# A change to a kernel

A Trainium2 kernel in raw Bass. Each change is traced through the code before it is run; then its result is given, and at the end why.

## The inputs

From the reference program:

~~~python
kernel_name = 'mk_gnn_resnorm_d2_gnn_r64_6af5fe'
~~~

The reference program's inputs, by name, type and shape:

~~~text
x: float32 [512, 128]
src: int32 [16896]
dst: int32 [16896]
edge_type_3: int32 [16896]
edge_weight: float32 [16896]
L0_gnn_conv1_wih: float32 [512, 128]
L0_gnn_conv1_whh: float32 [512, 128]
L0_gnn_conv1_bih: float32 [512]
L0_gnn_conv1_bhh: float32 [512]
L0_gnn_conv1_wl: float32 [128, 128]
L0_gnn_conv1_bl: float32 [128]
L0_gnn_conv1_wr: float32 [128, 128]
L0_gnn_conv2_wih: float32 [512, 128]
L0_gnn_conv2_whh: float32 [512, 128]
L0_gnn_conv2_bih: float32 [512]
L0_gnn_conv2_bhh: float32 [512]
L0_gnn_conv2_wl: float32 [128, 128]
L0_gnn_conv2_bl: float32 [128]
L0_gnn_conv2_wr: float32 [128, 128]
L1_gnn_weight: float32 [3, 128, 128]
~~~

## The kernel

This version passes the check below. Parts that the changes do not touch are left out, as marked.

~~~python
from contextlib import ExitStack
import numpy as np
import concourse.bass as bass
from concourse import mybir
F32 = mybir.dt.float32
F16 = mybir.dt.float16
I32 = mybir.dt.int32
ACT = mybir.ActivationFunctionType
ALU = mybir.AluOpType
P = 128
H_SCALE = 2.0 ** 8
W_SCALE = 2.0 ** 7
G_SCALE = H_SCALE * W_SCALE
X_SCALE = 2.0 ** 4
WX_SCALE = G_SCALE / X_SCALE
EPS = 1e-5
# ... lines 17 to 23 stand in the diff
                  bias_columns, bias_rows, turned_wih, turned_whh, turned_lin, bl, rgcn_w, out):
    N, C = x.shape
    E = src.shape[0]
    T = E // N
    NR = rgcn_w.shape[0]
# ... lines 29 to 40 stand in the diff
        return MODES[l][t] in "XP"
    def x_turn(l, t):
        return from_x.index((l, t))
    def x_slot(l, t, k):
        return by_x.index((l, t)) % XDEEP * K + k
    def x_fills(l, t):
        return by_x.index((l, t)) // XDEEP + 1
    def row_slot(l, t, k):
        return by_rows.index((l, t)) % DEEP * K + k
    def row_fills(l, t):
        return by_rows.index((l, t)) // DEEP + 1
    TILES = E // P
    NM = 12
    GR = NM // 2
# ... lines 55 to 62 left out
    GT = TILES - PT
    PICK_BLOCKS = (0, 5, 9, BLOCKS)
    PICK_PIECES = (3, 4, 1)
# ... lines 66 to 72 stand in the diff
    msg_rows = msg_table.rearrange("n (r c) -> (n r) c", c=C)
    code_table = nc.dram_tensor("code_table", (PT, P), F16, kind="Internal").ap()
    with ExitStack() as ctx:
        early, recurrent_only = ctx.enter_context(ExitStack()), ctx.enter_context(ExitStack())
        def sb_early(name, shape, dt):
            return early.enter_context(nc.sbuf_tensor(name, shape, dt))
        def sb_recurrent(name, shape, dt):
            return recurrent_only.enter_context(nc.sbuf_tensor(name, shape, dt))
        def sb(name, shape, dt):
            return ctx.enter_context(nc.sbuf_tensor(name, shape, dt))
        def sem(name):
            return ctx.enter_context(nc.semaphore(name))
        def pair(name):
            return [sem(f"{name}_{h}") for h in range(2)]
        gates = ctx.enter_context(nc.psum_tensor("gates", [P, 2, 2, 2 * HN], F32))
        work = ctx.enter_context(nc.psum_tensor("work", [P, 4, 512], F32))
        gate_bank = [gates[:, b // 2, b % 2, :] for b in range(4)]
        table_bank = [[gate_bank[2], gate_bank[3], work[:, 2, :], work[:, 3, :]],
                      [gate_bank[0], gate_bank[1], gate_bank[2], work[:, 2, :]]]
# ... lines 92 to 111 stand in the diff
        xg_lo = sb_recurrent("xg_lo", [P, 2, N], F16)
        act_g = sb_recurrent("act_g", [P, 2, HN], F32)
        act_if = sb_recurrent("act_if", [P, 2, 2 * HN], F32)
        act_o = sb_recurrent("act_o", [P, 2, HN], F32)
        tanh_c = sb_recurrent("tanh_c", [P, 2, HN], F32)
        prod_ig = sb_recurrent("prod_ig", [P, 2, HN], F32)
        prod_fc = sb_recurrent("prod_fc", [P, 2, HN], F32)
        cell = sb_recurrent("cell", [P, 2, HN], F32)
        recurrent_only.close()
        last_onehot = sb("pick_onehot2", [P, K, (PT - PE_FIRST[PICK_BLOCKS[2]]) * P], F16)
        msg_lo = sb("msg_lo", [P, AHEAD, GR, C], F16)
        edge_rows = sb("edge_rows", [P, 2, NG, C], F32)
        msg_full = sb("msg_full", [P, 2, GR, C], F32)
        table2_sb = sb("table2_sb", [P, K, NR * C], F32)
        picked = sb("picked", [P, 2, NPE * P], F16)
        x2 = sb("x2", [P, K, C], F32)
        yT = sb("yT", [P, N], F32)
        aggT = sb("aggT", [P, N], F32)
        x_nodes = sb("x_nodes", [P, K, C], F32)
        pick_onehot += [sb("pick_onehot1", [P, K, (PE_FIRST[PICK_BLOCKS[2]] - PE_FIRST[PICK_BLOCKS[1]]) * P], F16), last_onehot]
        bias_parts = sb("bias_parts", [P, 2, G], F16)
        bias_in_cols = sb("bias_in_cols", [P, 2, 2, 4], F32)
        bias_cols = sb("bias_cols", [P, 2, 4], F32)
        bl1_col = sb("bl1_col", [P, 1], F32)
        bl2_col = sb("bl2_col", [P, 1], F32)
        bl2_rows = sb("bl2_rows", [P, C], F32)
        rgcn_sb = sb("rgcn_sb", [P, NR, C], F32)
        src_steps = sb("src_steps", [P, T, K], I32)
        src_edges = sb("src_edges", [P, GT], I32)
        rel_edges = sb("rel_edges", [P, GT], I32)
        msg_index = sb("msg_index", [P, GT], I32)
        src_tiles = sb("src_tiles", [PT, P], I32)
        rel_picked = sb("rel_picked", [P, PT], I32)
        norm_scaled = sb("norm_scaled", [P, PT], F32)
        pick_scale = sb("pick_scale", [P, NR, PT], F32)
        code_tiles = sb("code_tiles", [PT, P], F16)
        dst_edges = sb("dst_edges", [P, TILES], I32)
# ... lines 149 to 152 left out
        ones16 = sb("ones16", [P, P], F16)
        zeros16 = sb("zeros16", [P, 512], F16)
        node_iota_i = sb("node_iota_i", [P, N], I32)
        node_iota = sb("node_iota", [P, N], F16)
        block_iota_i = sb("block_iota_i", [P, K], I32)
        block_iota = sb("block_iota", [P, K], F32)
        xT = sb("xT", [P, N], F32)
        xT_biased = sb("xT_biased", [P, N], F32)
        rgcn_centred = sb("rgcn_centred", [P, NR * C], F32)
        wihT = [sb(f"wihT{l}", [P, G], F32) for l in range(2)]
        whh_hi = [sb(f"whh_hi{l}", [P, G], F16) for l in range(2)]
        whh_lo = [sb(f"whh_lo{l}", [P, G], F16) for l in range(2)]
        linT = sb("linT", [P, 4, C], F32)
        rows = sb("rows", [P, SLOTS, G], F32)
        table_sb = rows[:, 0:K, :]
        x_rows = sb("x_rows", [P, XDEEP * K, C], F32)
        h1_rows = sb("h1_rows", [P, K, C], F32)
        h_full = sb("h_full", [P, 2, HN], F32)
        h_hi = sb("h_hi", [P, 2, HN], F16)
        h_lo = sb("h_lo", [P, 2, HN], F16)
        h1T = sb("h1T", [P, N], F32)
        stats = sb("stats", [P, K, 6], F32)
        mean_var = sb("mean_var", [P, K, 2], F32)
        eps_col = sb("eps_col", [P, 1], F32)
        std = sb("std", [P, K], F32)
        rstd = sb("rstd", [P, K], F32)
        x2_hi = sb("x2_hi", [P, K, C], F16)
        x2_lo = sb("x2_lo", [P, K, C], F16)
        rgcn_hi = sb("rgcn_hi", [P, NR * C], F16)
        rgcn_lo = sb("rgcn_lo", [P, NR * C], F16)
        dst_onehot = [rows[:, s // 2, s % 2 * (G // 2):(s % 2 + 1) * (G // 2)].bitcast(F16) for s in range(2 * NM)]
        code = sb("code", [P, PT * P], F16)
        result = sb("result", [P, K, C], F32)
        x_loaded = sem("x_loaded")
        wih_loaded = [sem(f"wih_loaded{l}") for l in range(2)]
        whh_loaded = [sem(f"whh_loaded{l}") for l in range(2)]
        bias_loaded = sem("bias_loaded")
        src_loaded = sem("src_loaded")
# ... lines 191 to 195 left out
        nodes_loaded = sem("nodes_loaded")
# ... lines 197 to 201 left out
        eps_ready = sem("eps_ready")
        iota_ready = sem("iota_ready")
        edge_ready = sem("edge_ready")
        bias_zeroed = sem("bias_zeroed")
        bias_ready = sem("bias_ready")
        src_rows_loaded = sem("src_rows_loaded")
        onehot_built = sem("onehot_built")
        h1_rows_ready = sem("h1_rows_ready")
        h1_stored = sem("h1_stored")
        src_first_loaded = sem("src_first_loaded")
        rows_turned = sem("rows_turned")
        x_hi_ready = sem("x_hi_ready")
        x_lo_ready = sem("x_lo_ready")
        wih_hi_ready = sem("wih_hi_ready")
        wih_lo_ready = sem("wih_lo_ready")
        x_turned = sem("x_turned")
        x_gathered = [sem(f"x_gathered_{part}") for part in ("hi", "lo")]
        xg_hi_ready = sem("xg_hi_ready")
        xg_lo_ready = sem("xg_lo_ready")
# ... lines 221 to 225 left out
        table_taken = pair("table_taken")
        table_stored = sem("table_stored")
        landed = [sem(f"landed{s}") for s in range(DEEP * K)]
        gates0 = pair("gates0")
        gates1 = pair("gates1")
        gates_o = pair("gates_o")
        if_ready = pair("if_ready")
        g_ready = pair("g_ready")
        o_ready = pair("o_ready")
        ig_ready = pair("ig_ready")
        c_ready = pair("c_ready")
        tanh_ready = pair("tanh_ready")
        h_hi_ready = pair("h_hi_ready")
        h_full_ready = pair("h_full_ready")
        h_lo_ready = pair("h_lo_ready")
# ... lines 241 to 249 left out
        yT_ready = pair("yT_ready")
        msg_projected = sem("msg_projected")
        msg_taken = pair("msg_taken")
# ... lines 253 to 264 left out
        edge_rows_in = [[sem(f"edge_rows_in{b}_{n}") for n in range(NG)] for b in range(2)]
# ... lines 266 to 279 left out
        def edge_column(c, m):
            by_pe, n = tiles_of(c)[m]
            column = PE_FIRST[c] + n if by_pe else PT + pool_first(c) + n
            return slice(column, column + 1)
# ... lines 284 to 291 left out
        product_bank = [gate_bank[0], gate_bank[1], work[:, 0, :], work[:, 2, :], work[:, 3, :], gate_bank[2]]
        def product_banks(c):
            return product_bank if c + 1 < BLOCKS else [*product_bank[:3], gate_bank[2]]
        def relation(c, n, r):
            return product_banks(c)[n][:, r * C:(r + 1) * C]
        def groups():
            return [(k, *group) for k, group in enumerate((c, first, end) for c, ends in enumerate(ENDS)
# ... lines 299 to 301 left out
        def gate_place(t, h, gate):
            if gate == GATE_O and apart(t):
                return o_bank[h]
            b, q = divmod(sum(BANKS, ()).index(gate), 2)
            return gates[:, h, b, q * HN:(q + 1) * HN]
        def steps_apart(l, t):
# ... lines 308 to 313 stand in the diff
        def steps_done(l, t):
            return l * T + t + 1
        def store_half(engine, h):
            engine.wait_ge(result_ready, 2 * (h + 1))
            engine.dma_start(out[h * HN:(h + 1) * HN, :].rearrange("(k p) c -> p k c", p=P),
                             result[:, 2 * h:2 * (h + 1), :]).then_inc(result_stored, 16)
        block = ctx.enter_context(nc.Block())
        @block.sync
        def _(sp):
# ... lines 323 to 329 stand in the diff
                sp.dma_start(bias_in[:, :, :], bias_rows).then_inc(bias_loaded, 16)
            sp.dma_start(whhT[0][:, :], turned_whh[0]).then_inc(whh_loaded[0], 16)
            if 0 in tabled:
                for k in range(K):
                    store_chunk(0, k)
                sp.wait_ge(table_stored, 16 * K)
# ... lines 336 to 344 stand in the diff
            sp.dma_start(bl1_col[:, :], bl[0].rearrange("(p a) -> p a", a=1)).then_inc(bl_loaded, 16)
            sp.dma_start(bl2_col[:, :], bl[1].rearrange("(p a) -> p a", a=1)).then_inc(bl_loaded, 16)
            sp.dma_start(bl2_rows[:, :], bl[1].partition_broadcast(P)).then_inc(bl_loaded, 16)
            sp.dma_start(rgcn_sb[:, :, :], rgcn_w.rearrange("r i o -> i r o")).then_inc(rgcn_loaded, 16)
            sp.dma_start(src_tiles[:, :], src[0:PT * P].rearrange("(t p) -> t p", p=P)).then_inc(edges_loaded, 16)
            for buf, a in ((rel_picked, rel_cols[:, 0:PT]), (src_edges, src_cols[:, PT:]), (rel_edges, rel_cols[:, PT:]),
                           (dst_edges, dst_cols), (norm_edges, norm_cols)):
                sp.dma_start(buf[:, :], a).then_inc(edges_loaded, 16)
            sp.wait_ge(code_computed, 1)
            sp.dma_start(code_table, code_tiles[:, :]).then_inc(code_stored, 16)
            sp.wait_ge(code_stored, 16)
            for c in range(BLOCKS):
                sp.wait_ge(h_full_ready[0], T // 4 + 2 * c)
                sp.dma_start(code[:, PE_FIRST[c] * P:PE_FIRST[c + 1] * P],
                             code_table[PE_FIRST[c]:PE_FIRST[c + 1], :].rearrange("t p -> (t p)").partition_broadcast(P)
                             ).then_inc(code_loaded, 16)
            for h in range(2):
                sp.wait_ge(h1_rows_ready, h + 1)
                sp.dma_start(h1_table[h * HN:(h + 1) * HN, :].rearrange("(k p) c -> p k c", p=P),
                             h1_rows[:, 2 * h:2 * (h + 1), :]).then_inc(h1_stored, 16)
            if 1 in tabled:
                for k in range(K):
                    store_chunk(1, k)
            for k in range(K):
                sp.wait_ge(msg_taken[k % 2], k // 2 + 1)
                sp.dma_start(msg_table[k * P:(k + 1) * P, :], table2_sb[:, k, :]).then_inc(msg_stored, 16)
            store_half(sp, 0)
            sp.wait_ge(result_stored, 32)
        @block.gpsimd
        def _(pool):
# ... lines 375 to 378 left out
            pool.iota(node_iota_i[:, :], pattern=[[1, N]], base=0, channel_multiplier=0).then_inc(iota_ready, 1)
# ... lines 380 to 385 left out
            for l, t in fetched:
                if (l, t) == (0, 2):
                    pool.wait_ge(src_loaded, 16)
                by_x_row = MODES[l][t] == "X"
                if by_x_row:
                    turn = by_x.index((l, t))
                    if turn >= XDEEP:
                        pool.wait_ge(rows_turned, 2 * (turn - XDEEP + 1))
                    if l == 1 and by_x[turn - 1][0] == 0:
                        pool.wait_ge(h1_stored, 32)
                else:
                    turn = by_rows.index((l, t))
                    if turn == 0 or by_rows[turn - 1][0] != l:
                        pool.wait_ge(table_stored, 16 * K * (tabled.index(l) + 1))
                    if turn >= DEEP:
                        pool.wait_ge(gates1[1], steps_done(*by_rows[turn - DEEP]))
                for k in range(K):
                    at = issued.index((l, t, k))
                    if at >= UNDER_WAY:
                        pool.wait_ge(*landing(*issued[at - UNDER_WAY]))
                    target, table = ((x_rows[:, x_slot(l, t, k), :], (x, h1_table)[l]) if by_x_row
                                     else (rows[:, row_slot(l, t, k), :], gate_table[l]))
                    pool.indirect_dma_start(target, None, table, bass.IndirectOffsetOnAxis(src_steps[:, t, k:k + 1], axis=0)
                                            ).then_inc(landing(l, t, k)[0], 16)
            pool.wait_ge(edge_ready, 2)
            pool.wait_ge(msg_stored, 16 * K)
# ... lines 412 to 423 left out
        @block.scalar
        def _(act):
# ... lines 426 to 431 stand in the diff
                act.activation(wih_hi[l][:, :], wihT[l][:, :], ACT.Copy, scale=WX_SCALE).then_inc(wih_hi_ready, 1)
            def high_of_x(half, nodes):
                act.activation(x_hi[:, half, :].rearrange("p k c -> p (k c)"), nodes, ACT.Copy, scale=X_SCALE
                               ).then_inc(x_hi_ready, 1)
            def take_x(l, t):
                i = x_turn(l, t)
                if MODES[l][t] == "X":
# ... lines 439 to 446 stand in the diff
                               scale=X_SCALE).then_inc(xg_hi_ready, 1)
            def table_part(l, k):
                act.wait_ge(projected, tabled.index(l) * K + k + 1)
                act.activation(table_sb[:, k, :], table_bank[l][k], ACT.Copy, scale=G_SCALE).then_inc(table_taken[0], 1)
            high_of_wih(0)
# ... lines 452 to 457 stand in the diff
            act.activation(whh_hi[0][:, :], whhT[0][:, :], ACT.Copy, scale=W_SCALE).then_inc(whh_hi_ready, 1)
            def tanh_of_cell(h, counted):
                act.wait_ge(c_ready[h], counted)
                act.activation(tanh_c[:, h, :], cell[:, h, :], ACT.Tanh).then_inc(tanh_ready[h], 1)
            def high_of_h(h, counted):
                act.wait_ge(h_full_ready[h], counted)
                act.activation(h_hi[:, h, :], h_full[:, h, :], ACT.Copy).then_inc(h_hi_ready[h], 1)
# ... lines 465 to 467 left out
            def biased_i_f(l, h, counted, wanted):
                act.wait_ge(gates0[h], counted)
                for gate in wanted:
                    ins = act.activation(act_if[:, h, gate * HN:(gate + 1) * HN], gates[:, h, 0, gate * HN:(gate + 1) * HN],
                                         ACT.Sigmoid, scale=1 / G_SCALE, bias=bias_cols[:, l, gate:gate + 1])
                ins.then_inc(if_ready[h], 1)
            def gate_g(h, counted, bias):
                act.wait_ge(gates1[h], counted)
                act.activation(act_g[:, h, :], gates[:, h, 1, 0:HN], ACT.Tanh, scale=1 / G_SCALE, bias=bias
# ... lines 477 to 483 left out
            for l in range(2):
                for t in range(T):
                    now = l * T + t + 1
                    bias_g, bias_o = ([bias_cols[:, l, gate:gate + 1] if of_x(l, t) else 0.0 for h in range(2)]
                                      for gate in (GATE_G, GATE_O))
                    if 0 < t < T - 1 and of_x(l, t + 1):
                        take_x(l, t + 1)
                    if l == 0 and 6 <= t < 10:
                        act.wait_ge(lin_loaded, 16)
                        act.activation(linT[:, t - 6, :], lin_in[:, t - 6, :], ACT.Copy,
# ... lines 494 to 496 left out
                    if l == 1 and t == 2:
                        act.activation(rgcn_hi[:, :], rgcn_sb[:, :, :].rearrange("p r c -> p (r c)"), ACT.Copy,
# ... lines 499 to 548 left out
            act.activation(yT[:, 0:HN], turned_bank[0], ACT.Copy).then_inc(yT_ready[0], 1)
# ... lines 550 to 576 left out
            for k, c, first, end in groups():
# ... lines 578 to 598 left out
                act.activation(msg_hi[:, k % AHEAD, 0:end - first, :], msg_full[:, k % 2, 0:end - first, :], ACT.Copy).then_inc(msg_hi_ready, 1)
# ... lines 600 to 602 left out
            for h in range(2):
                act.activation(aggT[:, h * HN:(h + 1) * HN], work[:, 1, h * HN:(h + 1) * HN], ACT.Relu
# ... lines 605 to 611 left out
        def _(dve):
# ... lines 613 to 620 left out
            def low_of_x(half, nodes, counted):
                dve.wait_ge(x_hi_ready, counted)
                dve.scalar_tensor_tensor(x_lo[:, half, :].rearrange("p k c -> p (k c)"), nodes, X_SCALE,
                                         x_hi[:, half, :].rearrange("p k c -> p (k c)"),
                                         op0=ALU.mult, op1=ALU.subtract).then_inc(x_lo_ready, 1)
# ... lines 626 to 629 left out
            def take_x(l, t):
                i = x_turn(l, t)
                if MODES[l][t] == "X":
                    dve.wait_ge(xg_hi_ready, 2 * (i + 1))
# ... lines 634 to 641 stand in the diff
                                         xg_hi[:, 0, h * HN:(h + 1) * HN], op0=ALU.mult, op1=ALU.subtract
# ... lines 643 to 649 stand in the diff
                    if b == K - 1:
                        ins.then_inc(onehot_built, 1)
            def high_of_bias(l):
# ... lines 653 to 655 left out
            def low_of_bias(l):
                dve.wait_ge(bias_ready, 2 * tabled.index(l) + 1)
# ... lines 658 to 668 left out
            def table_part(l, k):
                dve.wait_ge(projected, tabled.index(l) * K + k + 1)
# ... lines 671 to 673 left out
                              ).then_inc(cols_ready, 1)
            if 0 in tabled:
# ... lines 676 to 683 stand in the diff
                first, end = (q * tiles // PICK_PIECES[region] for q in (piece, piece + 1))
                dve.tensor_scalar(pick_onehot[region][:, b, first * P:end * P], code[:, (base + first) * P:(base + end) * P],
                                  block_iota[:, b:b + 1], None, op0=ALU.is_equal).then_inc(pick_onehot_ready, 1)
            def centre_weights():
                dve.wait_ge(mean_ready, 1)
                dve.tensor_tensor(rgcn_centred[:, :], rgcn_sb[:, :, :].rearrange("p r c -> p (r c)"),
                                  work[:, 0, 0:NR * C], ALU.subtract).then_inc(centred_ready, 1)
# ... lines 691 to 704 left out
            def first_cell(h):
                dve.wait_ge(g_ready[h], l * T + 1)
                dve.tensor_tensor(cell[:, h, :], act_if[:, h, 0:HN], act_g[:, h, :], ALU.mult).then_inc(c_ready[h], 1)
            def build_picks(blocks):
                if l == 1:
                    for b in blocks:
                        build_pick(0, b)
            def products(h, now):
                dve.wait_ge(if_ready[h], now)
                dve.tensor_tensor(prod_fc[:, h, :], act_if[:, h, HN:], cell[:, h, :], ALU.mult)
                dve.wait_ge(g_ready[h], now)
                dve.tensor_tensor(prod_ig[:, h, :], act_if[:, h, 0:HN], act_g[:, h, :], ALU.mult
# ... lines 717 to 720 left out
                                  ).then_inc(c_ready[h], 1)
            def before_steps(l):
# ... lines 723 to 732 stand in the diff
                        table_part(1, 1)
                        table_part(1, 2)
# ... lines 735 to 737 left out
            def beside_first_layer(t):
                if t == 4:
                    dve.tensor_copy(node_iota[:, :], node_iota_i[:, :])
                elif t == 5:
                    dve.wait_ge(edges_loaded, 96)
                    dve.tensor_copy(code_tiles[:, :], src_tiles[:, :]).then_inc(code_computed, 1)
                elif t == 6:
                    dve.tensor_copy(dst_f[:, :], dst_edges[:, :]).then_inc(edge_ready, 1)
                elif t == 7:
                    dve.scalar_tensor_tensor(msg_index[:, :], src_edges[:, :], float(NR), rel_edges[:, :],
                                             op0=ALU.mult, op1=ALU.add).then_inc(edge_ready, 1)
                elif t == 10:
                    if 1 in tabled:
                        high_of_bias(1)
# ... lines 752 to 761 stand in the diff
                    dve.tensor_scalar(xT_biased[:, :], xT[:, :], bl2_col[:, :], None, op0=ALU.add
                                      ).then_inc(residual_ready, 1)
                elif t in (19, 20, 22, 32):
                    dve.wait_ge(nodes_loaded, 16)
                    k = (19, 20, 22, 32).index(t)
                    dve.tensor_tensor(x_nodes[:, k, :], x_nodes[:, k, :], bl2_rows[:, :], ALU.add
                                      ).then_inc(residual_ready, 1)
                elif t == 12:
                    high_of_whh(1)
                elif t == 13:
                    low_of_whh(1)
                elif t == 21:
                    low_of_wih(1)
                elif t == 23:
                    dve.tensor_scalar(norm_scaled[:, :], norm_edges[:, 0:PT], 1 / (X_SCALE * W_SCALE), None, op0=ALU.mult
                                      ).then_inc(scales_ready, 1)
                elif 24 <= t < 24 + NR:
# ... lines 779 to 784 stand in the diff
                first_cell(0)
                new_h(0, l * T + 1)
                low_of_h(0, l * (T - 1) + 1)
                first_cell(1)
                high_of_h(1, l * T + 1)
# ... lines 790 to 795 stand in the diff
                    if l == 1 and t in spare[:K * PICK_PIECES[1]]:
                        build_pick(1, spare.index(t))
                    if l == 0:
                        beside_first_layer(t)
# ... lines 800 to 805 stand in the diff
                        build_picks(range(6, 8))
                    elif l == 1 and t == 12:
# ... lines 808 to 819 left out
            steps = [0]
            def link(ins):
                steps[0] += 1
# ... lines 823 to 826 left out
            def aggregate(chunks, counted):
                for n, k in enumerate(chunks):
                    dve.wait_ge(ln, counted + n + 1)
                    link(dve.bn_aggr(mean_var[:, k, :], stats[:, k, :]))
            def deviation(which):
                dve.wait_ge(ln_std, which + 1)
                link(dve.reciprocal(rstd[:, :], std[:, :]))
                dve.wait_ge(ln, steps[0])
# ... lines 835 to 845 left out
            dve.tensor_tensor(yT[:, HN:], turned_bank[1], xT_biased[:, HN:], ALU.add).then_inc(yT_ready[1], 1)
# ... lines 847 to 881 left out
            def build_behind_copies(c, k):
                gathered = GR - PE_TILES[c]
                for m in range(groups()[k][3] - groups()[k][2]):
                    dve.wait_ge(rows_taken, pool_first(c) + gathered + m + 1)
                    build_dst(*groups()[k], slice(m, m + 1))
            for k, c, first, end in groups():
                beside = 3 if first == 0 and 1 < c < BLOCKS - 1 else 0
                if first == 0:
                    adds = relations_of(c)
                    for n, (tile, r) in enumerate(adds):
                        add_relation(c, k, tile, r)
                        m = n + 1 + beside - len(adds)
                        if 0 <= m < beside:
                            build_dst(*groups()[k + 1], slice(m, m + 1))
                if k + 1 < len(groups()) and (first == 0 or c < 2):
                    build_dst(*groups()[k + 1], slice(GR // 2 if k == 0 else beside, None))
# ... lines 898 to 904 left out
            for h in range(2):
                dve.wait_ge(agg_turned, h + 1)
                counted = steps[0]
                count_stats((2 * h, 2 * h + 1))
                aggregate((2 * h, 2 * h + 1), counted)
            for h in range(2):
                dve.wait_ge(ln_std, 2 + h)
                link(dve.reciprocal(rstd[:, 2 * h:2 * h + 2], std[:, 2 * h:2 * h + 2]))
                dve.wait_ge(ln, steps[0])
                normalise(result, result_ready, range(2 * h, 2 * h + 2))
        @block.tensor
        def _(pe):
# ... lines 917 to 922 left out
            def keep_warm(bank, n):
                for _ in range(n):
# ... lines 925 to 936 stand in the diff
                bank = row_bank[x_turn(l, t) % 2]
                for k in range(K):
                    pe.wait_ge(*landing(l, t, k))
                    to = row_bank[k // 2][:, k % 2 * P:(k % 2 + 1) * P] if (l, t) == (0, 0) else bank[:, k * P:(k + 1) * P]
                    mm = pe.transpose(to, x_rows[:, x_slot(l, t, k), :], ident[:, :])
                    if k % 2 == 1:
                        mm.then_inc(rows_turned, 1)
            def opens_bank(t, gate):
                return gate in (GATE_I, GATE_G) or (gate == GATE_O and apart(t))
            def gathered_part(l, t, h, wanted, last=False, opens=True):
                i = x_turn(l, t)
                for gate in wanted:
                    for n, (w, x_part) in enumerate(((wih_hi, xg_hi), (wih_lo, xg_hi), (wih_hi, xg_lo))):
                        mm = pe.matmul(gate_place(t, h, gate), w[l][:, gate * P:(gate + 1) * P],
                                       x_part[:, i % 2, h * HN:(h + 1) * HN], start=(opens and opens_bank(t, gate) and n == 0),
                                       stop=(last and gate == wanted[-1] and n == 2), skip_group_check=True)
                return mm
            def gathered_taken(l, t):
                pe.wait_ge(xg_hi_ready, 2 * (x_turn(l, t) + 1))
                pe.wait_ge(xg_lo_ready, 2 * (x_turn(l, t) + 1))
            def first_gates(l):
                for h in range(2):
                    if l == 0:
                        pe.wait_ge(xg_lo_ready, h + 1)
# ... lines 961 to 985 left out
            for l in range(2):
# ... lines 987 to 993 left out
                def products(t, h, wanted, weights, state, last=False, opens=False):
                    for gate in wanted:
                        for n, w in enumerate(weights):
                            mm = pe.matmul(gate_place(t, h, gate), w[:, gate * P:(gate + 1) * P],
# ... lines 998 to 1036 left out
                for t in range(1, T):
                    input_first, input_second = ((picked_first, picked_second) if of_x(l, t)
                                                 else (gathered_first, gathered_second))
                    input_first(t, 0)
# ... lines 1041 to 1049 stand in the diff
                              skip_group_check=True)
                def sage_node_major(h):
                    pe.wait_ge(h_full_ready[h], T * (l + 1))
                    for k in range(2):
                        mm = pe.matmul(sum_bank[h][:, k * P:(k + 1) * P], h_full[:, h, k * P:(k + 1) * P],
                                       linT[:, 2, :], start=False, stop=(k == 1), skip_group_check=True)
                    mm.then_inc(sage_done, 1)
# ... lines 1057 to 1063 left out
                if l == 0:
# ... lines 1065 to 1073 left out
                    pe.matmul(work[:, 0, 0:NR * C], mean_of_rows[:, :], rgcn_sb[:, :, :].rearrange("p r c -> p (r c)"),
# ... lines 1075 to 1077 left out
                    for h in range(2):
                        pe.matmul(sage_bank[h], linT[:, 1, :], xT[:, h * HN:(h + 1) * HN], start=True, stop=False,
                                  skip_group_check=True)
                    sage_turned(0)
                    def turn_x(h):
                        for n in range(2):
                            k = 2 * h + n
                            mm = pe.transpose(x_bank[h][:, n * P:(n + 1) * P], h1T[:, k * P:(k + 1) * P], ident[:, :])
                        mm.then_inc(x_turned, 1)
# ... lines 1087 to 1091 left out
                    if 1 in tabled:
                        pe.wait_ge(o_ready[1], T)
                        for k in range(K):
# ... lines 1095 to 1102 stand in the diff
                        pe.matmul(sum_bank[k // 2][:, k % 2 * P:(k % 2 + 1) * P], h1T[:, k * P:(k + 1) * P],
                                  linT[:, 3, :], start=(k % 2 == 0), stop=False, skip_group_check=True)
                    pe.wait_ge(residual_ready, K + 1)
                    pe.matmul(turned_bank[0], ident[:, :], xT_biased[:, 0:HN], start=True, stop=False, skip_group_check=True)
                    for k in range(K):
                        pe.matmul(sum_bank[k // 2][:, k % 2 * P:(k % 2 + 1) * P], ident[:, :], x_nodes[:, k, :],
# ... lines 1109 to 1116 left out
            for k in range(K):
                pe.wait_ge(yT_ready[k // 2], 1)
                pe.matmul(gate_bank[k][:, 0:NR * C], yT[:, k * P:(k + 1) * P], rgcn_centred[:, :], start=True, stop=True
                          ).then_inc(msg_projected, 1)
            def pick_bank(c, h, part):
                return work[:, 2 * h + part, :] if c == 0 else gates[:, h, part, :]
            def pick(c):
# ... lines 1124 to 1127 left out
                for h, ends in enumerate(pick_parts(c)):
# ... lines 1129 to 1134 left out
                    for part, x2_part in enumerate((x2_hi, x2_lo)):
                        for k in range(K):
                            if c == 0 and h == 0:
                                pe.wait_ge((x2_hi_ready, x2_lo_ready)[part], 1 + k // 2)
                            mm = pe.matmul(pick_bank(c, h, part)[:, 0:end - first], x2_part[:, k, :], pick_onehot[region][:, k, first:end],
                                           start=(k == 0), stop=(k == K - 1))
                    mm.then_inc(x2_picked, 1)
            table_in_bank = {0: 0, 1: 1, 5: 2}
            def multiply(c):
                for n in range(PE_TILES[c]):
# ... lines 1145 to 1150 left out
                    for i, (part, w) in enumerate(((0, rgcn_hi), (0, rgcn_lo), (1, rgcn_hi))):
                        mm = pe.matmul(product_banks(c)[n][:, 0:NR * C], picked[:, part, n * P:(n + 1) * P], w[:, :],
                                       start=(i == 0), stop=(i == 2))
                    mm.then_inc(multiplied, 1)
# ... lines 1155 to 1159 left out
            def add_messages(k, count, part):
                for m in range(count):
                    mm = pe.matmul(work[:, 1, :], part[:, k % AHEAD, m, :], dst_onehot[k % AHEAD * GR + m], start=False, stop=False,
                                   skip_group_check=True)
                return mm
# ... lines 1165 to 1167 left out
            pe.matmul(work[:, 1, :], zeros16[:, 0:P], zeros16[:, :], start=True, stop=False, skip_group_check=True)
            for k, c, first, end in groups():
# ... lines 1170 to 1174 left out
                elif first == 0:
# ... lines 1176 to 1184 left out
            for h in range(2):
                pe.wait_ge(aggT_ready, h + 1)
                for k in range(2):
                    mm = pe.matmul(sum_bank[h][:, k * P:(k + 1) * P], aggT[:, h * HN + k * P:h * HN + (k + 1) * P],
                                   ident[:, :], start=False, stop=(k == 1), skip_group_check=True)
                mm.then_inc(agg_turned, 1)
_LSTM = ["wih", "whh", "bih", "bhh", "wl", "bl", "wr"]
_INS = (["x", "src", "dst", "edge_type_3", "edge_weight"]
        + [f"L0_gnn_conv{l}_{w}" for l in (1, 2) for w in _LSTM] + ["L1_gnn_weight"])
def lay_out(arrays):
    n, c = arrays["in_x"].shape
    laid = {"turned_x": arrays["in_x"].T}
    for l in range(2):
        for w in ("wih", "whh"):
# ... lines 1199 to 1205 stand in the diff
    laid["bias_rows"] = np.array(biases).reshape(2, 2, -1).transpose(1, 0, 2)
    for name, a in (("src", "src"), ("rel", "edge_type_3"), ("dst", "dst"), ("norm", "edge_weight")):
        laid[f"{name}_cols"] = arrays[f"in_{a}"].reshape(-1, P).T
    return {name: np.ascontiguousarray(a) for name, a in laid.items()}
def kernel(**inputs):
# ... lines 1211 to 1214 left out
    for name in _INS:
        a = np.ascontiguousarray(inputs[name])
        arrays[f"in_{name}"] = a
        aps[name] = nc.dram_tensor(f"in_{name}", a.shape, mybir.dt.from_np(a.dtype), kind="ExternalInput").ap()
    out = nc.dram_tensor("out", inputs["x"].shape, F32, kind="ExternalOutput").ap()
    laid = lay_out(arrays)
    for name, a in laid.items():
        arrays[name] = a
        aps[name] = nc.dram_tensor(name, a.shape, mybir.dt.from_np(a.dtype), kind="ExternalInput").ap()
    bl = [aps[f"L0_gnn_conv{l}_bl"] for l in (1, 2)]
    build_program(nc, aps["x"], aps["src"], aps["edge_type_3"], aps["turned_x"], aps["direct_rows"],
# ... lines 1226 to 1231 left out
~~~

## The check

Each version is built for the chip and then run in the instruction-level simulator with its race detector on. The run must end, and the outputs must be finite and agree with the reference within bounds. A version can fail by a data race, a semaphore race, a deadlock, NaN or inf, wrong values, a read of memory that it has not written, or a refusal by the build. The simulator fills memory that was never written with NaN and refuses most reads of bytes that still belong to an earlier tile.

## Change 1, to the kernel above

~~~diff
--- before.py
+++ after.py
@@ -17,7 +17,7 @@
 LO = 32
 WARM = 18
 STEPS = 33
-MODES = ("XXX" + "GXX" * 10, "PP" + "XGX" * 10 + "X")
+MODES = ("XXP" + "GGGP" * 6 + "G" * 6, "PPP" + "GGGP" * 6 + "G" * 6)
 GATE_I, GATE_F, GATE_G, GATE_O = range(4)
 BANKS = ((GATE_I, GATE_F), (GATE_G, GATE_O))
 def build_program(nc, x, src, rel, turned_x, direct_rows, step_columns, src_cols, rel_cols, dst_cols, norm_cols,
@@ -29,12 +29,13 @@
     K = N // P
     G = 4 * C
     HN = N // 2
-    DEEP, XDEEP = 5, 5
-    PICKED = 2
+    DEEP, XDEEP = 5, 2
     def steps_of(modes):
         return [(l, t) for l in range(2) for t in range(T) if MODES[l][t] in modes]
     by_rows, by_x, from_x = steps_of("G"), steps_of("X"), steps_of("XP")
     fetched = steps_of("GX")
+    by_pick = steps_of("P")
+    PICKED = sorted({t for _, t in by_pick}, key=lambda t: (t < 2, t))
     tabled = [l for l in range(2) if "G" in MODES[l]]
     SLOTS = DEEP * K if by_rows else 12
     def of_x(l, t):
@@ -66,7 +67,7 @@
     AHEAD = 4
     UNDER_WAY, EDGES_UNDER_WAY = 3, 2
     assert C == P and len(PE_TILES) == BLOCKS and N == G and NM <= SLOTS and T == STEPS
-    assert MODES[1][:PICKED] == "P" * PICKED and "P" not in MODES[0] + MODES[1][PICKED:] and MODES[0][:2] == "XX"
+    assert MODES[1][:2] == "PP" and MODES[0][:2] == "XX" and 2 in PICKED
     h1_table = nc.dram_tensor("h1_table", (N, C), F32, kind="Internal").ap()
     gate_table = [nc.dram_tensor(f"gate_table{l}", (N, G), F32, kind="Internal").ap() for l in range(2)]
     msg_table = nc.dram_tensor("msg_table", (N, NR * C), F32, kind="Internal").ap()
@@ -92,20 +93,20 @@
         row_bank = [work[:, 0, :], work[:, 1, :]]
         sage_bank = [work[:, 2, 0:HN], work[:, 1, 0:HN]]
         x_bank = [gate_bank[3][:, 0:HN], work[:, 3, 0:HN]]
-        pick_pair = [(work[:, 0, :], work[:, 1, :]), (gate_bank[3], work[:, 3, :])]
+        pick_pair = {(1, 1): (gate_bank[3], work[:, 3, :])}
         sum_bank = [work[:, b, 0:HN] for b in (3, 2)]
         o_bank = [work[:, b, 0:HN] for b in (2, 3)]
         turned_bank = [work[:, b, 0:HN] for b in (1, 0)]
         whhT = [sb_early(f"whhT{l}", [P, G], F32) for l in range(2)]
         lin_in = sb_early("lin_in", [P, 4, C], F32)
-        src_direct = sb_early("src_direct", [P, PICKED, N], I32)
+        src_direct = sb_early("src_direct", [P, len(PICKED), N], I32)
         bias_in = sb_early("bias_in", [2, 2, G], F32)
         early.close()
         pick_onehot = [sb("pick_onehot0", [P, K, PE_FIRST[PICK_BLOCKS[1]] * P], F16)]
         msg_hi = sb("msg_hi", [P, AHEAD, GR, C], F16)
         wih_hi = [sb_recurrent(f"wih_hi{l}", [P, G], F16) for l in (1, 0)][::-1]
         wih_lo = [sb_recurrent(f"wih_lo{l}", [P, G], F16) for l in range(2)]
-        src_onehot = sb_recurrent("src_onehot", [P, PICKED, K, N], F16)
+        src_onehot = sb_recurrent("src_onehot", [P, len(PICKED), K, N], F16)
         x_hi = sb_recurrent("x_hi", [P, K, C], F16)
         x_lo = sb_recurrent("x_lo", [P, K, C], F16)
         xg_hi = sb_recurrent("xg_hi", [P, 2, N], F16)
@@ -308,6 +309,8 @@
             return sum(apart(u) for u in range(T)) * l + sum(apart(u) for u in range(t + 1))
         def table_owner(k):
             return 0 if k in (0, 3) else 1
+        def picked_to(l, t, part):
+            return pick_pair.get((l, t), (work[:, 0, :], work[:, 1, :]))[part]
         def landing(l, t, k):
             turn = fetched.index((l, t))
             return landed[turn % DEEP * K + k], 16 * (turn // DEEP + 1)
@@ -323,7 +326,10 @@
             def store_chunk(l, k):
                 sp.wait_ge(table_taken[table_owner(k)], tabled.index(l) * (K // 2) + k // 2 + 1)
                 sp.dma_start(gate_table[l][k * P:(k + 1) * P, :], table_sb[:, k, :]).then_inc(table_stored, 16)
+            def load_rows(e):
+                sp.dma_start(src_direct[:, e, :], direct_rows[e, :].partition_broadcast(P)).then_inc(src_rows_loaded, 16)
             sp.dma_start(src_steps[:, 0:2, :], step_columns[:, 0:2, :]).then_inc(src_first_loaded, 16)
+            load_rows(0)
             sp.dma_start(src_steps[:, 2:, :], step_columns[:, 2:, :]).then_inc(src_loaded, 16)
             sp.dma_start(bias_in_cols[:, :, :, :], bias_columns).then_inc(cols_loaded, 16)
             if tabled:
@@ -336,9 +342,8 @@
             else:
                 sp.wait_ge(rows_turned, 4)
                 sp.dma_start(xT[:, :], turned_x).then_inc(x_loaded, 16)
-            sp.dma_start(x_nodes[:, :, :], x.rearrange("(k p) c -> p k c", p=P)).then_inc(nodes_loaded, 16)
-            sp.dma_start(src_direct[:, :, :].rearrange("p e n -> p (e n)"),
-                         direct_rows.rearrange("e n -> (e n)").partition_broadcast(P)).then_inc(src_rows_loaded, 16)
+            for e in range(1, len(PICKED)):
+                load_rows(e)
             sp.dma_start(lin_in[:, :, :], turned_lin).then_inc(lin_loaded, 16)
             sp.dma_start(wihT[1][:, :], turned_wih[1]).then_inc(wih_loaded[1], 16)
             sp.dma_start(whhT[1][:, :], turned_whh[1]).then_inc(whh_loaded[1], 16)
@@ -426,6 +431,7 @@
             act.dma_start(wihT[0][:, :], turned_wih[0]).then_inc(wih_loaded[0], 16)
             if 0 in tabled:
                 act.dma_start(xT[:, :], turned_x).then_inc(x_loaded, 16)
+            act.dma_start(x_nodes[:, :, :], x.rearrange("(k p) c -> p k c", p=P)).then_inc(nodes_loaded, 16)
             act.preload_act_table(ACT.Sigmoid)
             def high_of_wih(l):
                 act.wait_ge(wih_loaded[l], 16)
@@ -439,8 +445,8 @@
                     act.wait_ge(rows_turned, 2 * (by_x.index((l, t)) + 1))
                     act.activation(xg_hi[:, i % 2, :], row_bank[i % 2], ACT.Copy, scale=X_SCALE).then_inc(xg_hi_ready, 2)
                 else:
-                    act.wait_ge(x_gathered[0], t + 1)
-                    act.activation(xg_hi[:, i % 2, :], pick_pair[t][0], ACT.Copy).then_inc(xg_hi_ready, 2)
+                    act.wait_ge(x_gathered[0], by_pick.index((l, t)) + 1)
+                    act.activation(xg_hi[:, i % 2, :], picked_to(l, t, 0), ACT.Copy).then_inc(xg_hi_ready, 2)
             def take_half(h):
                 act.wait_ge(rows_turned, h + 1)
                 act.activation(xg_hi[:, 0, h * HN:(h + 1) * HN], row_bank[h][:, 0:HN], ACT.Copy,
@@ -452,6 +458,8 @@
             if 0 in tabled:
                 table_part(0, 0)
                 table_part(0, 3)
+            act.wait_ge(nodes_loaded, 16)
+            high_of_x(slice(0, K), x_nodes[:, :, :].rearrange("p k c -> p (k c)"))
             take_half(0)
             take_half(1)
             act.wait_ge(whh_loaded[0], 16)
@@ -634,8 +642,8 @@
                     dve.scalar_tensor_tensor(xg_lo[:, i % 2, :], row_bank[i % 2], X_SCALE, xg_hi[:, i % 2, :],
                                              op0=ALU.mult, op1=ALU.subtract).then_inc(xg_lo_ready, 2)
                 else:
-                    dve.wait_ge(x_gathered[1], t + 1)
-                    dve.tensor_copy(xg_lo[:, i % 2, :], pick_pair[t][1]).then_inc(xg_lo_ready, 2)
+                    dve.wait_ge(x_gathered[1], by_pick.index((l, t)) + 1)
+                    dve.tensor_copy(xg_lo[:, i % 2, :], picked_to(l, t, 1)).then_inc(xg_lo_ready, 2)
             def take_half(h):
                 dve.wait_ge(xg_hi_ready, h + 1)
                 dve.scalar_tensor_tensor(xg_lo[:, 0, h * HN:(h + 1) * HN], row_bank[h][:, 0:HN], X_SCALE,
@@ -643,7 +651,7 @@
                                          ).then_inc(xg_lo_ready, 1)
             def build_onehot(e, blocks):
                 dve.wait_ge(iota_ready, 3)
-                dve.wait_ge(src_rows_loaded, 16)
+                dve.wait_ge(src_rows_loaded, 16 * (e + 1))
                 for b in blocks:
                     ins = dve.tensor_scalar(src_onehot[:, e, b, :], src_direct[:, e, :], block_iota[:, b:b + 1], None,
                                             op0=ALU.is_equal)
@@ -676,8 +684,10 @@
                 table_part(0, 1)
                 table_part(0, 2)
             take_half(0)
+            low_of_x(slice(0, K), x_nodes[:, :, :].rearrange("p k c -> p (k c)"), 1)
             take_half(1)
             low_of_whh(0)
+            build_onehot(0, range(0, 2))
             def build_pick(region, n):
                 piece, b = divmod(n, K)
                 base, tiles = PE_FIRST[PICK_BLOCKS[region]], PE_FIRST[PICK_BLOCKS[region + 1]] - PE_FIRST[PICK_BLOCKS[region]]
@@ -723,10 +733,10 @@
                 if l == 1:
                     centre_weights()
                     for h in range(2):
-                        dve.wait_ge(x_hi_ready, h + 1)
+                        dve.wait_ge(x_hi_ready, h + 2)
                         dve.tensor_copy(h1_rows[:, 2 * h:2 * h + 2, :].rearrange("p k c -> p (k c)"), x_bank[h]
                                         ).then_inc(h1_rows_ready, 1)
-                        low_of_x(slice(2 * h, 2 * h + 2), x_bank[h], 1 + h)
+                        low_of_x(slice(2 * h, 2 * h + 2), x_bank[h], 2 + h)
                     if 1 in tabled:
                         if 0 in tabled:
                             dve.wait_ge(table_stored, 16 * K)
@@ -752,10 +762,6 @@
                 elif t == 11:
                     if 1 in tabled:
                         low_of_bias(1)
-                elif 14 <= t < 14 + K:
-                    build_onehot(0, range(t - 14, t - 13))
-                elif 27 <= t < 27 + K:
-                    build_onehot(1, range(t - 27, t - 26))
                 elif t == 18:
                     dve.wait_ge(bl_loaded, 48)
                     dve.wait_ge(x_loaded, 16)
@@ -779,6 +785,7 @@
                     dve.wait_ge(scales_ready, 1)
                     dve.scalar_tensor_tensor(pick_scale[:, t - 24, :], rel_picked[:, :], float(t - 24), norm_scaled[:, :],
                                              op0=ALU.is_equal, op1=ALU.mult).then_inc(scales_ready, 1)
+            onehot_steps = [t for t in range(2, T) if t + 1 not in PICKED][:K * (len(PICKED) - 1)]
             for l in range(2):
                 before_steps(l)
                 build_picks(range(0, 6))
@@ -790,6 +797,7 @@
                 new_h(1, l * T + 1)
                 if l == 0:
                     take_x(0, 1)
+                    build_onehot(0, range(2, K))
                 for t in range(1, T):
                     now, step = l * T + t + 1, l * (T - 1) + t
                     spare = [s for s in range(8, T) if s != 12]
@@ -800,6 +808,9 @@
                     low_of_h(1, step)
                     if t + 1 < T and of_x(l, t + 1):
                         take_x(l, t + 1)
+                    elif l == 0 and t in onehot_steps:
+                        e, b = divmod(onehot_steps.index(t), K)
+                        build_onehot(e + 1, range(b, b + 1))
                     if l == 1 and 4 <= t < 8:
                         build_picks(range(t + 4, t + 5))
                     elif l == 1 and t == 1:
@@ -925,12 +936,13 @@
                     pe.matmul(bank, zeros16[:, 0:P], zeros16[:, :], start=True, stop=True)
             pe.wait_ge(warm_ready, 1)
             keep_warm(work[:, 0, :], WARM)
-            def gather_x(t):
-                pe.wait_ge(onehot_built, t + 1)
+            def gather_x(l, t):
+                e = PICKED.index(t)
+                pe.wait_ge(onehot_built, e + 1)
                 for part, x_part in enumerate((x_hi, x_lo)):
                     for k in range(K):
-                        pe.wait_ge((x_hi_ready, x_lo_ready)[part], 1 + k // 2)
-                        mm = pe.matmul(pick_pair[t][part], x_part[:, k, :], src_onehot[:, t, k, :], start=(k == 0),
+                        pe.wait_ge((x_hi_ready, x_lo_ready)[part], 1 if l == 0 else 2 + k // 2)
+                        mm = pe.matmul(picked_to(l, t, part), x_part[:, k, :], src_onehot[:, e, k, :], start=(k == 0),
                                        stop=(k == K - 1), skip_group_check=True)
                     mm.then_inc(x_gathered[part], 1)
             def turn_rows(l, t):
@@ -1041,9 +1053,14 @@
                     input_second(t, 0)
                     if t + 1 < T and MODES[l][t + 1] == "X":
                         turn_rows(l, t + 1)
+                    elif t + 1 < T and MODES[l][t + 1] == "P":
+                        gather_x(l, t + 1)
                     input_first(t, 1)
-                    input_second(t, 1)
+                    if not of_x(l, t):
+                        input_second(t, 1)
                     recurrent(t, 0, l * (T - 1) + t)
+                    if of_x(l, t):
+                        input_second(t, 1)
                     recurrent(t, 1, l * (T - 1) + t)
                 def linear_turned(h):
                     pe.matmul(turned_bank[h], linT[:, 3, :], h1T[:, h * HN:(h + 1) * HN], start=(h == 1), stop=False,
@@ -1095,8 +1112,8 @@
                             add_bias(1, k, first=True)
                             project(1, h1T, k, last=True).then_inc(projected, 1)
                     pe.wait_ge(centred_ready, 1)
-                    gather_x(0)
-                    gather_x(1)
+                    gather_x(1, 0)
+                    gather_x(1, 1)
                     first_gates(1)
                 else:
                     for k in range(K):
@@ -1199,7 +1216,7 @@
             laid[f"turned_{w}{l}"] = arrays[f"in_L0_gnn_conv{l + 1}_{w}"].T
     laid["turned_lin"] = np.stack([arrays[f"in_L0_gnn_conv{l}_{w}"].T for l in (1, 2) for w in ("wl", "wr")], axis=1)
     steps = arrays["in_src"].reshape(n, -1)
-    laid["direct_rows"] = steps.T[0:2]
+    laid["direct_rows"] = steps.T[sorted({t for m in MODES for t, c in enumerate(m) if c == "P"}, key=lambda t: (t < 2, t))]
     laid["step_columns"] = steps.reshape(n // P, P, -1).transpose(1, 2, 0)
     biases = [[arrays[f"in_L0_gnn_conv{l}_{w}"].reshape(4, P) for w in ("bih", "bhh")] for l in (1, 2)]
     laid["bias_columns"] = np.array(biases).transpose(3, 0, 1, 2)
~~~

### Trace

**Step 1. Hunks in order.**
- `MODES`: new step kinds per layer.
- `XDEEP` 5→2, `by_pick` added, and `PICKED` becomes a sorted list. The assert is changed.
- `pick_pair` becomes a dict. `src_direct` and `src_onehot` grow with `len(PICKED)`.
- `picked_to` chooses between work banks 0/1 and the old second pair.
- sp: `load_rows(e)` issues one DMA per row on `src_rows_loaded`. The `x_nodes` load moves to act.
- act and dve: an `x_hi`/`x_lo` build for layer 0 is added, and counts on `x_hi_ready` shift by one.
- dve: `build_onehot` waits 16*(e+1) and gets new call sites.
- pe: `gather_x(l, t)` is called inside the step loop, and `input_second(t, 1)` moves for some modes.
- `laid["direct_rows"]` uses the same list of steps.

**Step 2. Modes and lists.** Layer 0 is "XXP" + 24 + 6 = 33 characters; layer 1 is also 33. P stands at t = 2, 6, 10, 14, 18, 22, 26 in layer 0, plus 0 and 1 in layer 1. The sort key `(t < 2, t)` gives `PICKED` = [2, 6, 10, 14, 18, 22, 26, 0, 1], nine entries. `direct_rows` uses the same key, so row e matches. The assert holds. `by_x` = [(0,0), (0,1)], which fits XDEEP 2. G steps begin at (0,3).

**Step 3. One-hot schedule.** Entry 0 is built before the steps (blocks 0, 1) and after `take_x(0, 1)` (blocks 2, 3). `onehot_steps` excludes t with t+1 picked: from 2..32, t = 5, 9, 13, 17, 21, 25 go, leaving 25, cut to 4*8 = 32, so 25 steps. That builds entries 1 to 6 (24 blocks) and one block of entry 7. But entries 7 and 8 (t = 0, 1 of layer 1) need eight blocks. Is the filter applied as read? `T` is 33, so range(2, 33) has 31 values, minus 6 is 25. `gather_x(1, 0)` waits `onehot_built` ≥ 8, while only 7 full entries increment it in the printed call sites (entry 0, then 1..6).

**Step 4. Is that count closed elsewhere?** `build_onehot` increments only at `b == K - 1`. Calls in the printed code: (0, range(0,2)), (0, range(2,K)), and the `onehot_steps` branch, guarded by `l == 0`. In the branch, index 23 gives divmod (5, 3), entry 6, block 3. Index 24 gives (6, 0), entry 7, block 0. `t` ends at 32. Thus `onehot_built` reaches 7. The old t = 14.. and 27.. calls are removed. `pe.wait_ge(onehot_built, e + 1)` for (1, 0) has e = 7 and asks for 8. PE blocks before `first_gates(1)`, the layer-1 gates never come, and dve makes no further `build_onehot`. Left-out dve lines (808 to 819) could hold another call, but they are unchanged lines, and the diff's printed calls are complete for removals. Unchanged code with the old two entries made its eight block builds at t = 14..17 and 27..30, both printed, and an unseen extra call would have over-counted. This is a stall on every schedule that reaches layer 1.

**Step 5. Earlier gathers.** Layer 0, t = 2: e = 0, wait 1, built after `take_x(0, 1)`. For t = 6, e = 1 wants blocks at t = 2, 3, 4, 6. `gather_x(0, 6)` is issued by PE at step 5, between `input_first(5, 0)` and the recurrent part of step 5. Entry 1's block 3 has index 3. `onehot_steps` = 2, 3, 4, 6, 7, 8, 10, ... so index 3 is t = 6. On dve, step 6's branch runs after `low_of_h(1, step)` of step 6, which needs step 5's gates. Before that, dve at t = 5 calls `take_x(0, 6)`, which waits `x_gathered[1]` ≥ 2.

**Step 6. That cycle followed.** PE at step 5 waits `onehot_built` ≥ 2. The second increment comes from dve at step 6. dve at step 5 needs `products` and `new_h` from PE's step 5 recurrent products, which are queued behind `gather_x(0, 6)` on PE. TensorE matmuls stay in program order, so nothing passes the wait. The filter `t + 1 not in PICKED` leaves only three slots (2, 3, 4) before step 5, and four blocks are needed. Could t = 1 count? The list starts at 2. So PE waits for dve and dve waits for PE. This closes a cycle already at step 5 of layer 0, unless `N // P` is not 4: N = G = 4*128 = 512, so K = 4.

**Step 7. Index loads.** Pool's `if (l, t) == (0, 2): pool.wait_ge(src_loaded, 16)` never fires, since (0, 2) is P and absent from `fetched`. The gather at (0, 3) reads `src_steps[:, 3, ...]`, written by the DMA on `src_loaded`. It also waits for `table_stored` ≥ 64, from later DMAs on the sp queue. The Trainium skill's DMA page says completion is not FIFO per issuing engine. No printed line waits on `src_loaded`. Pool may issue (0, 3) ahead of PE's step 5, so this possible race lies earlier in time.

**Step 8. `src_rows_loaded`.** Rows 1 to 8 are issued back to back, and the wait for e = 1 is 32. Per the DMA page, two DMAs in flight on one semaphore can fill each other's count. A possible semaphore race, touched at dve step 2.

**Step 9. Memory overlay.** `src_onehot` is now 9*4*512*2 = 36864 bytes (was 8192). From the base of `wih_hi`, the recurrent set is 4096 + 36864 + 2048 + 4096 + 2048 + 4096 + 2048 + 8192 = 63488 bytes. After `recurrent_only.close()`, `x_nodes` follows `last_onehot` (blocks 9 to 11, 14 KiB), `msg_lo` 6 KiB, `edge_rows` (NG KiB, at most 12), `msg_full` 6, `table2_sb` (NR at most 4, 8), `picked` at most 3, and three buffers of 2. That is at most 55 KiB, below 62 KiB. If closing returns space, as the stacks intend, `x_nodes` and `pick_onehot1` lie on live recurrent bytes.

**Step 10. What the overlay does.** `x_nodes` is loaded by an act DMA at the start and read by `low_of_x` on dve. It is read again at t = 19. Its bytes fall among `src_onehot`, `x_hi`, `x_lo`, `xg_hi`, `xg_lo`, `act_g` or `act_if`. Take `xg_hi`: act's `take_half(0)` writes it after `high_of_x` with no wait on dve's `low_of_x` read of `x_nodes`. The exact buffer depends on `PE_TILES` and `NG`, which are left out. For `act_g` or `act_if` there is a conflict with the late t = 19 update, and for a late `src_onehot` entry it is a dve overwrite.

**Step 11. Other places.** `gather_x(0, 2)` writes work 0 and 1 after `input_first(1, 0)` waits for xg of t = 1, which both readers of `row_bank[1]` have signalled. `x_hi_ready` counts 1 then 2, 3 agree with waits 2 + k // 2. `o_bank` is on work 2 and 3, apart from banks 0 and 1.

**Step 12. Weighing.** The step 5 wait cycle between PE and dve holds on every schedule by the printed lines: `onehot_built` has 1 where 2 is asked. The unguarded `src_steps` read, the shared `src_rows_loaded` and the overlay are possible faults and might be reported as races. Two of them occur earlier in time, but depend on how queue order and left-out sizes are treated. A stall is certain, so a hang ranks first, with a data race close behind.

Verdict before the run: it deadlocks (chance of passing: 3 in 100).

### Result

The version failed with a semaphore race.

~~~text
SemaphoreRace: DVE (I-3151) waits for semaphore $123 src_rows_loaded >= 32, which can be met by SP (I-67) (incremented it to 32) and also by SP (I-74) (incremented it to 144): on hardware the wait may pass after either.
~~~

## Trying a fix

Step 8 found it: DVE's `src_rows_loaded >= 32` counts I-67, row 1, yet I-74, row 8 and 144, can meet it. Row 0 needs its own semaphore, the rest a full count. Steps 3 to 7, 9 and 10 name further faults or possible ones, mended here; `DEEP` 4 offsets space.

~~~diff
--- before.py
+++ after.py
@@ -30,5 +30,5 @@
     G = 4 * C
     HN = N // 2
-    DEEP, XDEEP = 5, 2
+    DEEP, XDEEP = 4, 2
     def steps_of(modes):
         return [(l, t) for l in range(2) for t in range(T) if MODES[l][t] in modes]
@@ -105,30 +105,6 @@
         pick_onehot = [sb("pick_onehot0", [P, K, PE_FIRST[PICK_BLOCKS[1]] * P], F16)]
         msg_hi = sb("msg_hi", [P, AHEAD, GR, C], F16)
-        wih_hi = [sb_recurrent(f"wih_hi{l}", [P, G], F16) for l in (1, 0)][::-1]
-        wih_lo = [sb_recurrent(f"wih_lo{l}", [P, G], F16) for l in range(2)]
-        src_onehot = sb_recurrent("src_onehot", [P, len(PICKED), K, N], F16)
-        x_hi = sb_recurrent("x_hi", [P, K, C], F16)
-        x_lo = sb_recurrent("x_lo", [P, K, C], F16)
-        xg_hi = sb_recurrent("xg_hi", [P, 2, N], F16)
-        xg_lo = sb_recurrent("xg_lo", [P, 2, N], F16)
-        act_g = sb_recurrent("act_g", [P, 2, HN], F32)
-        act_if = sb_recurrent("act_if", [P, 2, 2 * HN], F32)
-        act_o = sb_recurrent("act_o", [P, 2, HN], F32)
-        tanh_c = sb_recurrent("tanh_c", [P, 2, HN], F32)
-        prod_ig = sb_recurrent("prod_ig", [P, 2, HN], F32)
-        prod_fc = sb_recurrent("prod_fc", [P, 2, HN], F32)
-        cell = sb_recurrent("cell", [P, 2, HN], F32)
-        recurrent_only.close()
-        last_onehot = sb("pick_onehot2", [P, K, (PT - PE_FIRST[PICK_BLOCKS[2]]) * P], F16)
-        msg_lo = sb("msg_lo", [P, AHEAD, GR, C], F16)
-        edge_rows = sb("edge_rows", [P, 2, NG, C], F32)
-        msg_full = sb("msg_full", [P, 2, GR, C], F32)
-        table2_sb = sb("table2_sb", [P, K, NR * C], F32)
-        picked = sb("picked", [P, 2, NPE * P], F16)
-        x2 = sb("x2", [P, K, C], F32)
-        yT = sb("yT", [P, N], F32)
-        aggT = sb("aggT", [P, N], F32)
+        pick_onehot.append(sb("pick_onehot1", [P, K, (PE_FIRST[PICK_BLOCKS[2]] - PE_FIRST[PICK_BLOCKS[1]]) * P], F16))
         x_nodes = sb("x_nodes", [P, K, C], F32)
-        pick_onehot += [sb("pick_onehot1", [P, K, (PE_FIRST[PICK_BLOCKS[2]] - PE_FIRST[PICK_BLOCKS[1]]) * P], F16), last_onehot]
         bias_parts = sb("bias_parts", [P, 2, G], F16)
         bias_in_cols = sb("bias_in_cols", [P, 2, 2, 4], F32)
@@ -184,4 +160,29 @@
         dst_onehot = [rows[:, s // 2, s % 2 * (G // 2):(s % 2 + 1) * (G // 2)].bitcast(F16) for s in range(2 * NM)]
         code = sb("code", [P, PT * P], F16)
+        wih_hi = [sb_recurrent(f"wih_hi{l}", [P, G], F16) for l in (1, 0)][::-1]
+        wih_lo = [sb_recurrent(f"wih_lo{l}", [P, G], F16) for l in range(2)]
+        src_onehot = sb_recurrent("src_onehot", [P, len(PICKED), K, N], F16)
+        x_hi = sb_recurrent("x_hi", [P, K, C], F16)
+        x_lo = sb_recurrent("x_lo", [P, K, C], F16)
+        xg_hi = sb_recurrent("xg_hi", [P, 2, N], F16)
+        xg_lo = sb_recurrent("xg_lo", [P, 2, N], F16)
+        act_g = sb_recurrent("act_g", [P, 2, HN], F32)
+        act_if = sb_recurrent("act_if", [P, 2, 2 * HN], F32)
+        act_o = sb_recurrent("act_o", [P, 2, HN], F32)
+        tanh_c = sb_recurrent("tanh_c", [P, 2, HN], F32)
+        prod_ig = sb_recurrent("prod_ig", [P, 2, HN], F32)
+        prod_fc = sb_recurrent("prod_fc", [P, 2, HN], F32)
+        cell = sb_recurrent("cell", [P, 2, HN], F32)
+        recurrent_only.close()
+        last_onehot = sb("pick_onehot2", [P, K, (PT - PE_FIRST[PICK_BLOCKS[2]]) * P], F16)
+        msg_lo = sb("msg_lo", [P, AHEAD, GR, C], F16)
+        edge_rows = sb("edge_rows", [P, 2, NG, C], F32)
+        msg_full = sb("msg_full", [P, 2, GR, C], F32)
+        table2_sb = sb("table2_sb", [P, K, NR * C], F32)
+        picked = sb("picked", [P, 2, NPE * P], F16)
+        x2 = sb("x2", [P, K, C], F32)
+        yT = sb("yT", [P, N], F32)
+        aggT = sb("aggT", [P, N], F32)
+        pick_onehot.append(last_onehot)
         result = sb("result", [P, K, C], F32)
         x_loaded = sem("x_loaded")
@@ -206,5 +207,5 @@
         bias_zeroed = sem("bias_zeroed")
         bias_ready = sem("bias_ready")
-        src_rows_loaded = sem("src_rows_loaded")
+        src_rows_loaded = pair("src_rows_loaded")
         onehot_built = sem("onehot_built")
         h1_rows_ready = sem("h1_rows_ready")
@@ -328,5 +329,6 @@
                 sp.dma_start(gate_table[l][k * P:(k + 1) * P, :], table_sb[:, k, :]).then_inc(table_stored, 16)
             def load_rows(e):
-                sp.dma_start(src_direct[:, e, :], direct_rows[e, :].partition_broadcast(P)).then_inc(src_rows_loaded, 16)
+                sp.dma_start(src_direct[:, e, :], direct_rows[e, :].partition_broadcast(P)
+                             ).then_inc(src_rows_loaded[min(e, 1)], 16)
             sp.dma_start(src_steps[:, 0:2, :], step_columns[:, 0:2, :]).then_inc(src_first_loaded, 16)
             load_rows(0)
@@ -390,5 +392,5 @@
             issued = [(l, t, k) for l, t in fetched for k in range(K)]
             for l, t in fetched:
-                if (l, t) == (0, 2):
+                if (l, t) == (0, 3):
                     pool.wait_ge(src_loaded, 16)
                 by_x_row = MODES[l][t] == "X"
@@ -652,5 +654,5 @@
             def build_onehot(e, blocks):
                 dve.wait_ge(iota_ready, 3)
-                dve.wait_ge(src_rows_loaded, 16 * (e + 1))
+                dve.wait_ge(src_rows_loaded[min(e, 1)], 16 * (len(PICKED) - 1) if e else 16)
                 for b in blocks:
                     ins = dve.tensor_scalar(src_onehot[:, e, b, :], src_direct[:, e, :], block_iota[:, b:b + 1], None,
@@ -786,5 +788,4 @@
                     dve.scalar_tensor_tensor(pick_scale[:, t - 24, :], rel_picked[:, :], float(t - 24), norm_scaled[:, :],
                                              op0=ALU.is_equal, op1=ALU.mult).then_inc(scales_ready, 1)
-            onehot_steps = [t for t in range(2, T) if t + 1 not in PICKED][:K * (len(PICKED) - 1)]
             for l in range(2):
                 before_steps(l)
@@ -809,6 +810,6 @@
                     if t + 1 < T and of_x(l, t + 1):
                         take_x(l, t + 1)
-                    elif l == 0 and t in onehot_steps:
-                        e, b = divmod(onehot_steps.index(t), K)
+                    if l == 0:
+                        e, b = divmod(t - 1, K)
                         build_onehot(e + 1, range(b, b + 1))
                     if l == 1 and 4 <= t < 8:
~~~

Each row wait now counts every increment of its semaphore. Steps 1 to 32 build 32 blocks, so each one-hot is finished one step before its gather. Recurrent buffers sit last, and only late tensors reuse their bytes. `DEEP` 4 gives back 8 KiB, but the recurrent set needs about 62 KiB, so the SBUF total may be refused. Left-out lines that rely on the old modes or the old overlay could show a further race. Chance of passing: 50 in 100.

The patched version passed the check.

The run confirms that the whole patch passes; no run tested a hunk alone, and the patched version was not run on a chip. Full counts cure the race, but entry 1 now waits for rows 2 to 8 too. `DEEP` 4 gives up one step's four row slots; that and the overlay move guess at left-out sizes. "one step before its gather" fails for entry 7, done at step 28 and gathered only after step 32. The try says that row 0 "needs its own semaphore", but the report does not name the wait of 16, and `sp` waits for `table_stored` between row 0 and row 1; whether row 0 needs one is untested.

## Why change 1 failed

An increment that a wait did not count is safe if it is ordered after the wait, or after the increments counted; here a later row's increment is neither. The skill's DMA page warns of such shared semaphores. In the first passing kernel one DMA and a wait of 16 gave protection. A chip would be exposed: `build_onehot` could compare stale `src_direct` bytes, and PE would then gather wrong rows.

The trace in hindsight. Step 8 found the cause but left it "possible", and step 12 ranked "The step 5 wait cycle" first. The checker objects when an increment that the wait did not count, ordered neither after the wait nor after the increments counted, may meet the wait, and this wait stands at DVE step 2, before PE's blocked gather at step 5.

The hang recounts correctly: entry 1 gets steps 2, 3, 4 and 6, and all 25 steps finish only entries 1 to 6, so that with entry 0 seven are built where `gather_x(1, 0)` asks for eight. No run shows it, since the race was reported first. The patched version lacks it: entry 1 is built at steps 1 to 4, and entries 7 and 8 at 25 to 32.

Step 7's missing wait on `src_loaded` was not reported; the patched version restores it at (0, 3). By step 9's bound `x_nodes` shares addresses with the recurrent set if closing returns space; which buffer it meets, and so which conflict of step 10 follows, stays unproved, since sizes are left out. The patched version places `x_nodes` and `pick_onehot1` clear of the recurrent buffers, and its pass does not show whether that was needed.

To carry over. When a change splits one load into several DMAs on one semaphore, check every wait below the total: unless the later increments are ordered after that wait, or after the increments that it counts, it does not identify which DMA landed. Rank such a wait by where it is first executed, ahead of a hang that comes later.
